# Start-up rework: first expert's Wo load moved to the GpSimd queue, x stages of slots 1 and 2 pulled forward, and a steady loop of four slots per trip

A Trainium2 kernel in raw Bass, reviewed for correctness before it was run.

## The reference

~~~python
import numpy as np
import jax
import jax.numpy as jnp
def _softmax(x, axis=-1):
    return jax.nn.softmax(x, axis=axis)
def _gelu(x):
    return jax.nn.gelu(x, approximate=True)
def _silu(x):
    return jax.nn.silu(x)
def _sigmoid(x):
    return jax.nn.sigmoid(x)
def _layernorm(x, axis=-1, eps=1e-05):
    m = jnp.mean(x, axis=axis, keepdims=True)
    v = jnp.var(x, axis=axis, keepdims=True)
    return (x - m) / jnp.sqrt(v + eps)
def _scatter_add(tgt, idx, src, axis=0):
    return tgt.at[idx].add(src)
def _segment_sum(src, seg, n):
    return jax.ops.segment_sum(src, seg, n)
kernel_name = 'mk_cond_seq_d2_seqx_r2_309a82'
def setup_inputs(seed: int=0):
    np.random.seed(seed)
    _w = jnp.asarray
    def _rec_inputs():
        import jax
        import jax.numpy as jnp
        _rk = jax.random.key(seed)
        x = -0.0002928 + 1 * jax.random.normal(jax.random.fold_in(_rk, 1), (128, 128, 512), jnp.float32)
        _lenS = 128 - jax.random.randint(jax.random.fold_in(_rk, 7), (128,), 0, max(1, 128 // 4) + 1, jnp.int32)
        _lenS2 = 128 - jax.random.randint(jax.random.fold_in(_rk, 8), (128,), 0, max(1, 128 // 4) + 1, jnp.int32)
        itok_B_0_7 = jax.random.randint(jax.random.fold_in(_rk, 11), (128,), 0, 8, jnp.int32)
        condB_theta = jax.random.uniform(jax.random.fold_in(_rk, 12), (128,), jnp.float32, 0.0, 0.983423)
        condB_phi = jax.random.uniform(jax.random.fold_in(_rk, 13), (128,), jnp.float32, 0.0, 0.961312)
        return (x, itok_B_0_7, condB_theta, condB_phi)
    x, itok_B_0_7, condB_theta, condB_phi = _rec_inputs()
    def _L0_cond_setup():
        import jax, jax.numpy as jnp
        import numpy as np
        E, H, I = (8, 512, 2048)
        B, S = (4, 512)
        LN_EPS = 1e-12
        key = jax.random.key(seed)
        ks = jax.random.split(key, 8)
        x = jax.random.normal(ks[0], (B, S, H), dtype=jnp.float32)
        expert_idx = jax.random.randint(ks[1], (B,), 0, E, dtype=jnp.int64)
        Wi = jax.random.normal(ks[2], (E, H, I), dtype=jnp.float32) * 0.02
        bi = jnp.zeros((E, I), dtype=jnp.float32)
        Wo = jax.random.normal(ks[3], (E, I, H), dtype=jnp.float32) * 0.02
        bo = jnp.zeros((E, H), dtype=jnp.float32)
        gamma = jnp.ones((E, H), dtype=jnp.float32)
        beta = jnp.zeros((E, H), dtype=jnp.float32)
        return {'input_tensor': x, 'expert_idx': expert_idx, 'Wi': Wi, 'bi': bi, 'Wo': Wo, 'bo': bo, 'gamma': gamma, 'beta': beta}
    _L0_cond_all = _L0_cond_setup()
    _L0_cond_in = {k: v for k, v in _L0_cond_all.items() if k in ('Wi', 'bi', 'Wo', 'bo', 'gamma', 'beta')}
    del _L0_cond_all
    def _L1_cond_setup():
        import jax, jax.numpy as jnp
        import numpy as np
        key = jax.random.key(seed)
        k1, k2, k3 = jax.random.split(key, 3)
        B, N, D = (16, 2048, 512)
        embeddings = jax.random.normal(k1, (B, N, D), dtype=jnp.float32)
        theta = jax.random.uniform(k2, (B,), dtype=jnp.float32)
        phi = jax.random.uniform(k3, (B,), dtype=jnp.float32)
        return {'embeddings': embeddings, 'theta': theta, 'phi': phi}
    _L1_cond_all = _L1_cond_setup()
    _L1_cond_in = {k: v for k, v in _L1_cond_all.items() if k in ()}
    del _L1_cond_all
    return {'x': x, 'itok_B_0_7': itok_B_0_7, 'condB_theta': condB_theta, 'condB_phi': condB_phi, 'L0_cond_Wi': _L0_cond_in['Wi'], 'L0_cond_bi': _L0_cond_in['bi'], 'L0_cond_Wo': _L0_cond_in['Wo'], 'L0_cond_bo': _L0_cond_in['bo'], 'L0_cond_gamma': _L0_cond_in['gamma'], 'L0_cond_beta': _L0_cond_in['beta']}
def reference(x, itok_B_0_7, condB_theta, condB_phi, L0_cond_Wi, L0_cond_bi, L0_cond_Wo, L0_cond_bo, L0_cond_gamma, L0_cond_beta):
    import jax
    import jax.numpy as jnp
    def _L0_cond_ref(input_tensor, expert_idx, Wi, bi, Wo, bo, gamma, beta):
        import jax, jax.numpy as jnp
        import numpy as np
        E, H, I = (8, 512, 2048)
        B, S = (4, 512)
        LN_EPS = 1e-12
        Wi_b = Wi[expert_idx]
        bi_b = bi[expert_idx]
        Wo_b = Wo[expert_idx]
        bo_b = bo[expert_idx]
        g_b = gamma[expert_idx]
        be_b = beta[expert_idx]
        h = jax.nn.gelu(jnp.einsum('bsh,bhi->bsi', input_tensor, Wi_b) + bi_b[:, None, :], approximate=False)
        o = jnp.einsum('bsi,bih->bsh', h, Wo_b) + bo_b[:, None, :]
        r = o + input_tensor
        mu = jnp.mean(r, axis=-1, keepdims=True)
        var = jnp.mean(jnp.square(r - mu), axis=-1, keepdims=True)
        y = (r - mu) * jax.lax.rsqrt(var + LN_EPS)
        return y * g_b[:, None, :] + be_b[:, None, :]
    def _L1_cond_ref(embeddings, theta, phi):
        import jax, jax.numpy as jnp
        import numpy as np
        B, N, D = embeddings.shape
        e = embeddings.reshape(B, N, D // 4, 4)
        ct = jnp.cos(theta)[:, None, None]
        st = jnp.sin(theta)[:, None, None]
        cp = jnp.cos(phi)[:, None, None]
        sp = jnp.sin(phi)[:, None, None]
        x0, x1, x2, x3 = (e[..., 0], e[..., 1], e[..., 2], e[..., 3])
        out = jnp.stack([x0 * ct + x1 * st, -x0 * st + x1 * ct, x2 * cp + x3 * sp, -x2 * sp + x3 * cp], axis=-1)
        return out.reshape(B, N, D)
    x = _L0_cond_ref(x, itok_B_0_7, L0_cond_Wi, L0_cond_bi, L0_cond_Wo, L0_cond_bo, L0_cond_gamma, L0_cond_beta)
    x = _L1_cond_ref(x, condB_theta, condB_phi)
    return x
_drawn_inputs = setup_inputs
def setup_inputs(seed=0):
    import zlib
    import numpy as np
    out = dict(_drawn_inputs(seed))
    spreads = {'L0_cond_bi': (0.0, 0.1),
     'L0_cond_bo': (0.0, 0.1),
     'L0_cond_gamma': (1.0, 0.2),
     'L0_cond_beta': (0.0, 0.1)}
    factors = {}
    for name, (base, spread) in spreads.items():
        noise = np.random.default_rng([zlib.crc32(name.encode()), seed]).standard_normal(out[name].shape)
        drawn = base * np.exp(spread * noise) if base else spread * noise
        out[name] = jnp.asarray(drawn.astype(out[name].dtype))
    for name, factor in factors.items():
        out[name] = (out[name] * factor).astype(out[name].dtype)
    return out
~~~

## The kernel before

This version passed the check below.

~~~python
import concourse.bass as bass
from concourse import mybir
from contextlib import ExitStack
F32 = mybir.dt.float32
F16 = mybir.dt.float16
I32 = mybir.dt.int32
ALU = mybir.AluOpType
ACT = mybir.ActivationFunctionType
AX = mybir.AxisListType
ADD_LANES = bass.bass_isa.ReduceOp.add
P = 128
BANK = 512
LN_EPS = 1e-12
EXP1 = 1 << 23
EXP2 = 1 << 24
SCALE, INVERSE, BOUND = 204, 50, 65
SCALE_F, INVERSE_F = 268, -14
TWO_PI_PARTS = (6.28125, 0.0019350051879882812, 3.0199159819567e-07)
TO_INTEGER = 1.5 * 2.0 ** 23
BELOW_PI = 3.1415925
class Steps:
    def __init__(self, engine, sem):
        self.engine, self.sem, self.n = engine, sem, 0
    def step(self, ins):
        ins.then_inc(self.sem, 1)
        self.n += 1
        self.engine.wait_ge(self.sem, self.n)
    def clear(self):
        self.engine.sem_clear(self.sem)
        self.n = 0
def expert_mlp_rotate_kernel(nc, x, itok, theta, phi, Wi, bi, Wo, bo, gamma, beta, out):
    S, T, H = x.shape
    E, _, I = Wi.shape
    KH, KI = H // P, I // P
    NB = I // BANK
    GC = KI // NB
    Q = 4
    QN = H * I // P // Q
    XB = 5
    assert T == P and S == P and H == BANK and E % 2 == 0 and NB == Q == KH
    ctx = ExitStack()
    with ctx:
        def sb(name, shape, dt=F32):
            return ctx.enter_context(nc.sbuf_tensor(name, shape, dt))
        def pb(name, shape, dt=F32):
            return ctx.enter_context(nc.psum_tensor(name, shape, dt))
        def sem(name):
            return ctx.enter_context(nc.semaphore(name))
        wi16 = sb("wi16", [P, 2, 2, KH, I], F16)
        wo16 = sb("wo16", [P, 2, 2, KI, H], F16)
        staged = sb("staged", [P, 2, QN])
        bi_all = sb("bi_all", [P, 2, I])
        bgb_all = sb("bgb_all", [P, 2, 3, H])
        h16 = sb("h16", [P, NB, 2, BANK], F16)
        hT16 = sb("hT16", [P, NB, 2, GC, P], F16)
        xbuf = sb("xbuf", [P, XB, H])
        x16 = sb("x16", [P, 2, H], F16)
        xT16 = sb("xT16", [P, 2, 2, KH, P], F16)
        y = sb("y", [P, H])
        rot = sb("rot", [P, S, 6])
        tab = sb("tab", [1, 3 * S + 2 * E + 1], I32)
        BATCH, RANK, BUF, EXPERT, BEFORE = 0, S, 2 * S, 3 * S, 3 * S + E
        tok = sb("tok", [P, 7])
        SS, SX, ZS, TM, TB = (tok[:, j:j + 1] for j in range(5))
        HSCALE = [tok[:, j:j + 1] for j in (5, 6)]
        inv = sb("inv", [P, XB, 2])
        ISX, ISH = range(2)
        ex = sb("ex", [P, 2, 4])
        IWI, AWI, NBI, IWO = range(4)
        wscale = sb("wscale", [P, 2])
        ln = sb("ln", [P, 16])
        consts = sb("consts", [P, 6], I32)
        pool_s = sb("pool_s", [P, 4])
        boot_ss = sb("boot_ss", [P, 2 * Q + 3])
        ones_m = sb("ones_m", [P, P])
        spare = sb("spare", [P, 1])
        z_ps = pb("z_ps", [P, NB, BANK])
        o_ps = pb("o_ps", [P, 2, BANK])
        r_ps = pb("r_ps", [P, H])
        boot_ps = pb("boot_ps", [P, BANK])
        hid = hT16[:].rearrange("p n a c t -> p (n a c t)").bitcast(F32)
        keys_i = hid[:, 0:129].bitcast(I32)
        iota_i = hid[:, 132:261].bitcast(I32)
        keys_e = hid[:, 264:393]
        keys_k = hid[:, 396:525]
        iota_f = hid[:, 528:657]
        less = hid[:, 660:788]
        onehot = hid[:, 792:920]
        onehot_r = hid[:, 924:924 + E]
        after_r = hid[:, 940:940 + E + 1]
        ones = hid[:, 960:961]
        cols = hid[:, 964:980]
        angle = hid[:, 980:1010]
        spread = hid[:, 1024:1024 + 4 * P]
        s_idx = sem("s_idx")
        s_angin = sem("s_angin")
        s_iota = sem("s_iota")
        s_pool = sem("s_pool")
        s_dve = sem("s_dve")
        s_act = sem("s_act")
        s_ang = sem("s_ang")
        s_sin = sem("s_sin")
        s_less = sem("s_less")
        s_rankp = sem("s_rankp")
        s_onehot = sem("s_onehot")
        s_tabp = sem("s_tabp")
        s_tables = sem("s_tables")
        s_braw = [sem(f"s_braw{i}") for i in range(2 * Q)]
        s_bsq = sem("s_bsq")
        s_bsqb = sem("s_bsqb")
        s_bsum = sem("s_bsum")
        s_bscale = sem("s_bscale")
        s_bhi = sem("s_bhi")
        s_blo = sem("s_blo")
        s_bg2 = sem("s_bg2")
        s_bias = [sem(f"s_bias{i}") for i in range(2)]
        s_bgb = [sem(f"s_bgb{i}") for i in range(2)]
        s_bbias = sem("s_bbias")
        s_bbgb = sem("s_bbgb")
        s_stage = [sem(f"s_stage{i}") for i in range(2)]
        s_wi = sem("s_wi")
        s_wo = sem("s_wo")
        s_x = [sem(f"s_x{i}") for i in range(2)]
        s_y = sem("s_y")
        s_sq = sem("s_sq")
        s_sx = sem("s_sx")
        s_xT = sem("s_xT")
        s_xhi = sem("s_xhi")
        s_xlo = sem("s_xlo")
        s_g1 = sem("s_g1")
        s_z = sem("s_z")
        s_free = sem("s_free")
        s_gelu = sem("s_gelu")
        s_hT = [sem(f"s_hT{i}") for i in range(NB)]
        s_hhi = sem("s_hhi")
        s_hlo = [sem(f"s_hlo{i}") for i in range(NB)]
        s_g2 = sem("s_g2")
        s_res = sem("s_res")
        s_ln = sem("s_ln")
        s_turn = sem("s_turn")
        s_done = sem("s_done")
        block = ctx.enter_context(nc.Block())
        def slot_value(engine, table, s, top, least=0):
            return engine.value_load(tab[0:1, bass.ds(s + table, 1)], min_val=least, max_val=top)
        def pipeline(engine, iteration):
            iteration(1, 1)
            iteration(2, 0)
            with engine.Fori(1, (S - 4) // 2) as i:
                iteration(i * 2 + 1, 1, True)
                iteration(i * 2 + 2, 0, True)
            for s in range(S - 3, S + 2):
                iteration(s, s % 2)
        def there(s, d, inner):
            return inner or 0 <= s + d < S
        def wi_quarter(e, q):
            return Wi[bass.ds(e, 1), q * P:(q + 1) * P, :].rearrange("e p n -> p (e n)")
        def wo_quarter(e, q):
            rows = slice(q * GC * P, (q + 1) * GC * P)
            return Wo[bass.ds(e, 1), rows, :].rearrange("e (c p) n -> p (e c) n", p=P)
        def by_rows(region):
            return region.rearrange("p (c n) -> p c n", n=H)
        def load_bi(queue, e, b, landed):
            queue.dma_start(bi_all[:, b, :], bi[bass.ds(e, 1), :].broadcast_to([P, I])).then_inc(landed, 16)
        def load_bgb(queue, e, b, landed):
            for j, v in enumerate((bo, gamma, beta)):
                queue.dma_start(bgb_all[:, b, j, :], v[bass.ds(e, 1), :].broadcast_to([P, H])).then_inc(landed, 16)
        @block.sync
        def _(sp):
            sp.dma_start(keys_i[:, 0:S], itok.partition_broadcast(P)).then_inc(s_idx, 16)
            sp.dma_start(keys_i[:, S:S + 1], itok.rearrange("(p o) -> p o", o=1)).then_inc(s_idx, 16)
            sp.dma_start(angle[:, 0:1], theta.rearrange("(p o) -> p o", o=1)).then_inc(s_angin, 16)
            sp.dma_start(angle[:, 1:2], phi.rearrange("(p o) -> p o", o=1)).then_inc(s_angin, 16)
            sp.wait_ge(s_tables, 1)
            e0 = slot_value(sp, EXPERT, 0, E - 1)
            raw = wi16[:, 1].rearrange("p a k n -> p (a k n)").bitcast(F32)
            for q in range(Q):
                sp.dma_start(raw[:, q * QN:(q + 1) * QN], wi_quarter(e0, q)).then_inc(s_braw[q], 16)
            load_bi(sp, e0, 0, s_bbias)
            raw = wo16[:, 1].rearrange("p a k n -> p (a k n)").bitcast(F32)
            for q in range(Q):
                sp.dma_start(by_rows(raw[:, q * QN:(q + 1) * QN]), wo_quarter(e0, q)).then_inc(s_braw[Q + q], 16)
            load_bgb(sp, e0, 0, s_bbgb)
            def transpose_x(k):
                sp.wait_ge(s_xlo, 1)
                sp.sem_clear(s_xlo)
                sp.dma_start_transpose(xT16[:, k].rearrange("p a k t -> p (a k) t"),
                                       x16[:].rearrange("p a n -> p (a n)")).then_inc(s_xT, 16)
            def transpose_h(n):
                sp.wait_ge(s_hlo[n], 1)
                sp.sem_clear(s_hlo[n])
                sp.dma_start_transpose(hT16[:, n].rearrange("p a c t -> p (a c) t"),
                                       h16[:, n].rearrange("p a t -> p (a t)")).then_inc(s_hT[n], 16)
            def iteration(s, k, inner=False):
                if there(s, -1, inner):
                    transpose_h(NB - 1)
                if there(s, 1, inner):
                    transpose_x(1 - k)
                if there(s, 0, inner):
                    for n in range(NB - 1):
                        if not inner and s == 1:
                            sp.wait_ge(s_bg2, n + 1)
                        transpose_h(n)
            iteration(-1, 1)
            iteration(0, 0)
            pipeline(sp, iteration)
        @block.gpsimd
        def _(pool):
            g = nc.gpsimd
            chain = Steps(pool, s_pool)
            g.iota(iota_i[:, 0:S], [[1, S]], base=0, channel_multiplier=0)
            g.iota(iota_i[:, S:S + 1], [[1, 1]], base=0, channel_multiplier=1)
            for j, c in enumerate((EXP2, EXP1, SCALE * EXP1, INVERSE * EXP1, (INVERSE + 30) * EXP1,
                                   BOUND * EXP1)):
                g.memset(consts[:, j:j + 1], c)
            g.memset(ones_m[:], 1.0).then_inc(s_iota, 1)
            def scale_of(ss, scale_out, outs, chain):
                c = consts
                chain.step(g.tensor_tensor(pool_s[:, 1:2].bitcast(I32), ss.bitcast(I32), c[:, 0:1], ALU.divide))
                chain.step(g.tensor_tensor(pool_s[:, 2:3].bitcast(I32), pool_s[:, 1:2].bitcast(I32), c[:, 1:2], ALU.mult))
                t = pool_s[:, 2:3].bitcast(I32)
                if scale_out is not None:
                    chain.step(g.tensor_tensor(scale_out.bitcast(I32), c[:, 2:3], t, ALU.subtract))
                for o, j in outs:
                    chain.step(g.tensor_tensor(o.bitcast(I32), t, c[:, j:j + 1], ALU.add))
            def scales(what, ss, b, chain):
                col = lambda k: ex[:, b, k:k + 1]
                if what == "wi":
                    scale_of(ss, wscale[:, 0:1], [(col(IWI), 3), (col(AWI), 4)], chain)
                elif what == "wo":
                    scale_of(ss, wscale[:, 1:2], [(col(IWO), 3)], chain)
                else:
                    scale_of(ss, None, [(col(NBI), 5)], chain)
            PIECE = 512
            def fold(acc):
                w = QN // 2
                while w:
                    chain.step(g.tensor_tensor(acc[:, 0:w], acc[:, 0:w], acc[:, w:2 * w], ALU.add))
                    w //= 2
                return acc[:, 0:1]
            def split(hi, lo, raw, scale):
                chain.step(g.tensor_scalar(hi, raw, scale, 1.0, ALU.mult, ALU.mult))
                chain.step(g.tensor_scalar(raw, raw, scale, 1.0, ALU.mult, ALU.mult))
                chain.step(g.tensor_tensor(lo, raw, hi, ALU.subtract))
            pool.wait_ge(s_blo, 2 * Q)
            g.engine_nop().then_inc(s_wo, 1)
            def rank(r, b):
                chain.clear()
                boot = r == 1
                e = slot_value(pool, EXPERT, r, E - 1)
                before = None if boot else slot_value(pool, BEFORE, r - 1, S, 1)
                def stage(j):
                    m, q = j // (2 * Q), j % Q
                    to = staged[:, j % 2, :]
                    if m == 0:
                        pool.dma_start(to, wi_quarter(e, q)).then_inc(s_stage[j % 2], 16)
                    else:
                        pool.dma_start(by_rows(to), wo_quarter(e, q)).then_inc(s_stage[j % 2], 16)
                def quarter(j):
                    pool.wait_ge(s_stage[j % 2], ((r - 1) * 2 * Q + j // 2 + 1) * 16)
                    return staged[:, j % 2, :]
                def used(j):
                    if j + 2 < 4 * Q:
                        stage(j + 2)
                stage(0)
                stage(1)
                j = 0
                for m, w in enumerate((wi16, wo16)):
                    hi = w[:, b, 0].rearrange("p k n -> p (k n)")
                    lo = w[:, b, 1].rearrange("p k n -> p (k n)")
                    room = lo.bitcast(F32)
                    acc, sq = room[:, 0:QN], room[:, QN:2 * QN]
                    for q in range(Q):
                        raw = quarter(j)
                        if j == 0 and not boot:
                            pool.wait_ge(s_res, before)
                        if j == 2 * Q and not boot:
                            pool.wait_ge(s_ln, before)
                        for at in range(0, QN, PIECE):
                            p = slice(at, at + PIECE)
                            to = (acc if q == 0 else sq)[:, p]
                            chain.step(g.tensor_tensor(to, raw[:, p], raw[:, p], ALU.mult))
                            if q:
                                chain.step(g.tensor_tensor(acc[:, p], acc[:, p], sq[:, p], ALU.add))
                        used(j)
                        if j == 0:
                            load_bi(pool, e, b, s_bias[b])
                        if j == 2 * Q:
                            load_bgb(pool, e, b, s_bgb[b])
                        j += 1
                    fold(acc)
                    chain.step(g.partition_all_reduce(pool_s[:, 0:1], acc[:, 0:1], P, ADD_LANES))
                    scales(("wi", "wo")[m], pool_s[:, 0:1], b, chain)
                    if m == 0:
                        pool.wait_ge(s_bias[b], (r + 1) // 2 * 16)
                        chain.step(g.tensor_tensor(acc, bi_all[:, b, :], bi_all[:, b, :], ALU.mult))
                        fold(acc)
                        scales("bi", acc[:, 0:1], b, chain)
                    for q in range(Q):
                        raw = quarter(j)
                        for at in range(0, QN, PIECE):
                            p, o = slice(at, at + PIECE), slice(q * QN + at, q * QN + at + PIECE)
                            split(hi[:, o], lo[:, o], raw[:, p], wscale[:, m:m + 1])
                        used(j)
                        j += 1
                    if m == 1:
                        pool.wait_ge(s_bgb[b], (r + 1) // 2 * 48)
                    g.engine_nop().then_inc((s_wi, s_wo)[m], 1)
            for r in range(1, E):
                rank(r, r % 2)
        @block.scalar
        def _(act):
            a = nc.scalar
            chain = Steps(act, s_act)
            def load_x(s, k, b):
                act.dma_start(xbuf[:, bass.ds(s % XB, 1), :].rearrange("p a n -> p (a n)"),
                              x[bass.ds(b, 1), :, :].rearrange("a t n -> t (a n)")).then_inc(s_x[k], 16)
            def x_of(s):
                return xbuf[:, bass.ds(s % XB, 1), :].rearrange("p a n -> p (a n)")
            def fetch_x(s, k):
                b = slot_value(act, BATCH, s, S - 1)
                if not isinstance(s, int) or s >= XB:
                    act.wait_ge(s_res, s - XB + 1)
                load_x(s, k, b)
            def sum_x(s, k):
                act.wait_ge(s_x[k], 16)
                act.sem_clear(s_x[k])
                a.activation(boot_ps[:], x_of(s), ACT.Square, accum_out=SS).then_inc(s_sq, 1)
            def hi_x(s):
                act.wait_ge(s_sx, 1)
                act.sem_clear(s_sx)
                a.activation(x16[:, 0, :], x_of(s), ACT.Copy, scale=SX).then_inc(s_xhi, 1)
            def gelu_bank(s, k, n):
                bank = z_ps[:, n, :]
                act.wait_ge(s_z, s * NB + n + 1)
                a.activation(bank, bank, ACT.Gelu).then_inc(s_gelu, 1)
                act.wait_ge(s_gelu, s * NB + n + 1)
                if not isinstance(s, int) or s >= 1:
                    act.wait_ge(s_hT[n], s * 16)
                a.activation(h16[:, n, 0, :], bank, ACT.Copy, scale=HSCALE[k]).then_inc(s_hhi, 1)
            half = lambda ap, j: ap.rearrange("p (d f) -> p d f", f=4)[:, :, 2 * j:2 * j + 2]
            def turn_own(s):
                for j in range(2):
                    last = a.activation(half(y[:], j), half(r_ps[:], j), ACT.Copy,
                                        scale=rot[:, bass.ds(s, 1), j:j + 1].rearrange("p a n -> p (a n)"))
                last.then_inc(s_turn, 1)
            def store(s):
                b = slot_value(act, BATCH, s, S - 1)
                act.wait_ge(s_done, s + 1)
                act.dma_start(out[bass.ds(b, 1), :, :].rearrange("a t n -> t (a n)"), y[:]).then_inc(s_y, 16)
            def iteration(s, k, inner=False):
                ahead, here, last = there(s, 1, inner), there(s, 0, inner), there(s, -2, inner)
                if ahead:
                    act.wait_ge(s_xT, (s + 1) * 16)
                if here:
                    gelu_bank(s, k, 0)
                if ahead:
                    hi_x(s + 1)
                if there(s, -3, inner):
                    store(s - 3)
                if here:
                    gelu_bank(s, k, 1)
                if there(s, 2, inner):
                    fetch_x(s + 2, k)
                if there(s, -3, inner):
                    act.wait_ge(s_y, (s - 2) * 16)
                if here:
                    gelu_bank(s, k, 2)
                elif last:
                    act.wait_ge(s_ln, s - 1)
                if last:
                    turn_own(s - 2)
                if here:
                    gelu_bank(s, k, 3)
                if there(s, 2, inner):
                    sum_x(s + 2, k)
            raws = [w[:, 1].rearrange("p a k n -> p (a k n)").bitcast(F32) for w in (wi16, wo16)]
            his = [w[:, 0, 0].rearrange("p k n -> p (k n)") for w in (wi16, wo16)]
            drop = his[1].bitcast(F32)[:, 0:QN]
            def squares(m, q):
                act.wait_ge(s_braw[m * Q + q], 16)
                n = m * Q + q
                chain.step(a.activation(drop, raws[m][:, q * QN:(q + 1) * QN], ACT.Square,
                                        accum_out=boot_ss[:, n:n + 1]))
                a.nop().then_inc(s_bsq, 1)
            def bias_squares():
                act.wait_ge(s_bbias, 16)
                for h in range(2):
                    chain.step(a.activation(drop[:, 0:I // 2], bi_all[:, 0, h * I // 2:(h + 1) * I // 2], ACT.Square,
                                            accum_out=boot_ss[:, 2 * Q + 1 + h:2 * Q + 2 + h]))
                a.nop().then_inc(s_bsqb, 1)
            def hi_parts(m):
                act.wait_ge(s_bscale, m + 1)
                for q in range(Q):
                    c = slice(q * QN, (q + 1) * QN)
                    a.activation(his[m][:, c], raws[m][:, c], ACT.Copy,
                                 scale=wscale[:, m:m + 1]).then_inc(s_bhi, 1)
            act.wait_ge(s_tables, 1)
            load_x(0, 0, slot_value(act, BATCH, 0, S - 1))
            act.wait_ge(s_ang, 1)
            a.activation(angle[:, 20:24], angle[:, 16:20], ACT.Sin).then_inc(s_sin, 1)
            squares(0, 0)
            act.wait_ge(s_tables, 2)
            sum_x(0, 0)
            squares(0, 1)
            fetch_x(1, 1)
            hi_x(0)
            squares(0, 2)
            squares(0, 3)
            chain.step(a.activation(spare[:], boot_ss[:, 0:1], ACT.Gelu))
            bias_squares()
            hi_parts(0)
            sum_x(1, 1)
            for q in range(Q):
                squares(1, q)
            iteration(0, 0)
            hi_parts(1)
            pipeline(act, iteration)
            store(S - 1)
            act.wait_ge(s_y, 16 * S)
        @block.vector
        def _(dve):
            v = nc.vector
            chain = Steps(dve, s_dve)
            step = chain.step
            step(v.memset(ones, 1.0))
            dve.wait_ge(s_idx, 32)
            dve.wait_ge(s_iota, 1)
            step(v.tensor_copy(keys_e, keys_i))
            step(v.tensor_copy(iota_f, iota_i))
            step(v.tensor_scalar(keys_k, keys_e, 0.0, float(E), ALU.is_lt, ALU.mult))
            step(v.tensor_tensor(keys_e, keys_e, keys_k, ALU.add))
            step(v.tensor_scalar(keys_e, keys_e, 0.0, E - 1.0, ALU.max, ALU.min))
            step(v.scalar_tensor_tensor(out=keys_k, in0=keys_e, scalar=float(S), in1=iota_f, op0=ALU.mult, op1=ALU.add))
            least = cols[0:1, 5:7].bitcast(I32)
            step(v.tensor_reduce(cols[0:1, 5:6], keys_k[0:1, 0:S], AX.X, ALU.min))
            step(v.tensor_copy(least[:, 1:2], cols[0:1, 5:6]))
            step(v.tensor_scalar(tab[0:1, EXPERT:EXPERT + 1], least[:, 1:2], S.bit_length() - 1, None, ALU.logical_shift_right))
            v.tensor_scalar(tab[0:1, BATCH:BATCH + 1], least[:, 1:2], S - 1, None, ALU.bitwise_and).then_inc(s_tables, 1)
            dve.wait_ge(s_angin, 32)
            turns, r = angle[:, 4:6], angle[:, 8:10]
            step(v.tensor_scalar(turns, angle[:, 0:2], 1.0 / 6.283185307179586, TO_INTEGER, ALU.mult, ALU.add))
            step(v.tensor_scalar(turns, turns, -TO_INTEGER, None, ALU.add))
            step(v.tensor_copy(r, angle[:, 0:2]))
            for part in TWO_PI_PARTS:
                step(v.scalar_tensor_tensor(out=r, in0=turns, scalar=-part, in1=r, op0=ALU.mult, op1=ALU.add))
            step(v.tensor_scalar(angle[:, 18:20], r, BELOW_PI, -BELOW_PI, ALU.min, ALU.max))
            step(v.scalar_tensor_tensor(out=r, in0=angle[:, 18:20], scalar=-1.0, in1=angle[:, 18:20],
                                        op0=ALU.mult, op1=ALU.max))
            v.tensor_scalar(angle[:, 16:18], r, -1.0, 1.5707963267948966, ALU.mult, ALU.add).then_inc(s_ang, 1)
            pos, start, first, rank, fe = (cols[:, j:j + 1] for j in range(5))
            e_col, k_col, i_col = keys_e[:, S:S + 1], keys_k[:, S:S + 1], iota_f[:, S:S + 1]
            step(v.tensor_scalar(less, keys_k[:, 0:S], k_col, None, ALU.is_lt))
            step(v.reduce_sum(pos, less, AX.X))
            step(v.tensor_scalar(less, keys_e[:, 0:S], e_col, None, ALU.is_lt))
            step(v.reduce_sum(start, less, AX.X))
            step(v.tensor_tensor(first, pos, start, ALU.is_equal))
            step(v.tensor_tensor(fe, first, e_col, ALU.mult))
            step(v.tensor_scalar(onehot, iota_f[:, 0:S], pos, None, ALU.is_equal))
            v.tensor_scalar(less, keys_e[:, 0:S], e_col, None, ALU.is_gt).then_inc(s_less, 1)
            dve.wait_ge(s_rankp, 1)
            step(v.tensor_copy(rank, boot_ps[:, 0:1]))
            step(v.tensor_scalar(onehot_r, iota_f[:, 0:E], rank, None, ALU.is_equal))
            step(v.tensor_scalar(after_r, iota_f[:, 0:E + 1], rank, None, ALU.is_gt))
            v.engine_nop().then_inc(s_onehot, 1)
            dve.wait_ge(s_tabp, 1)
            v.tensor_copy(tab[0:1, BATCH + 1:BATCH + S], boot_ps[0:1, 1:S])
            v.tensor_copy(tab[0:1, EXPERT + 1:EXPERT + E], boot_ps[0:1, 2 * S + 1:2 * S + E])
            v.tensor_copy(tab[0:1, BEFORE:BEFORE + E + 1], boot_ps[0:1, 3 * S:3 * S + E + 1])
            step(v.tensor_copy(tab[0:1, RANK:RANK + S], boot_ps[0:1, S:2 * S]))
            step(v.tensor_scalar(tab[0:1, BUF:BUF + S], tab[0:1, RANK:RANK + S], 1, None, ALU.bitwise_and))
            v.engine_nop().then_inc(s_tables, 1)
            def row(tile, b, cols=slice(None)):
                cols = cols if isinstance(cols, tuple) else (cols,)
                return tile[(slice(None), bass.ds(b, 1), *cols)].rearrange("p a n -> p (a n)")
            def as_int(ap):
                return ap.bitcast(I32)
            def scale_x(s):
                dve.wait_ge(s_sq, s + 1)
                if not isinstance(s, int) or s >= 1:
                    dve.wait_ge(s_xhi, s)
                step(v.tensor_scalar(as_int(TM), as_int(SS), 24, None, ALU.logical_shift_right))
                step(v.tensor_scalar(as_int(row(inv, s % XB, slice(ISX, ISX + 1))), as_int(TM),
                                     float(EXP1), float(INVERSE * EXP1), ALU.mult, ALU.add))
                step(v.tensor_scalar(as_int(SX), as_int(TM), float(-EXP1), float(SCALE * EXP1),
                                     ALU.mult, ALU.add))
                v.engine_nop().then_inc(s_sx, 1)
            def scale_h(s, k, b):
                isx = row(inv, s % XB, slice(ISX, ISX + 1))
                ish = row(inv, s % XB, slice(ISH, ISH + 1))
                of = lambda k: row(ex, b, slice(k, k + 1))
                step(v.tensor_scalar(TB, isx, of(AWI), of(NBI), ALU.mult, ALU.add))
                step(v.tensor_scalar(as_int(TM), as_int(TB), 23, None, ALU.logical_shift_right))
                step(v.tensor_scalar(as_int(HSCALE[k]), as_int(TM), float(-EXP1), float(SCALE_F * EXP1), ALU.mult, ALU.add))
                step(v.tensor_scalar(as_int(ish), as_int(TM), float(EXP1), float(INVERSE_F * EXP1), ALU.mult, ALU.add))
                step(v.tensor_scalar(ZS, isx, of(IWI), None, ALU.mult))
            def z_bank(s, n, b):
                dve.wait_ge(s_g1, s * NB + n + 1)
                hb = slice(n * BANK, (n + 1) * BANK)
                v.scalar_tensor_tensor(out=z_ps[:, n, :], in0=z_ps[:, n, :], scalar=ZS,
                                       in1=row(bi_all, b, hb), op0=ALU.mult, op1=ALU.add).then_inc(s_z, 1)
            def lo_x(s):
                dve.wait_ge(s_xhi, s + 1)
                v.scalar_tensor_tensor(out=x16[:, 1, :], in0=row(xbuf, s % XB), scalar=SX, in1=x16[:, 0, :],
                                       op0=ALU.mult, op1=ALU.subtract).then_inc(s_xlo, 1)
            def lo_group(s, k, n):
                dve.wait_ge(s_hhi, s * NB + n + 1)
                v.scalar_tensor_tensor(out=h16[:, n, 1, :], in0=z_ps[:, n, :], scalar=HSCALE[k], in1=h16[:, n, 0, :],
                                       op0=ALU.mult, op1=ALU.subtract).then_inc(s_hlo[n], 1)
                v.engine_nop().then_inc(s_free, 1)
            os, mean, var, t, rstd = ln[:, 0:1], ln[:, 1:2], ln[:, 2:3], ln[:, 3:4], ln[:, 4:5]
            def residual(s, k, b):
                dve.wait_ge(s_g2, s + 1)
                step(v.tensor_scalar(os, row(inv, s % XB, slice(ISH, ISH + 1)), row(ex, b, slice(IWO, IWO + 1)), None, ALU.mult))
                v.scalar_tensor_tensor(out=r_ps[:], in0=o_ps[:, k, :], scalar=os, in1=row(xbuf, s % XB),
                                       op0=ALU.mult, op1=ALU.add).then_inc(s_res, 1)
            def moments(s, b):
                dve.wait_ge(s_res, s + 1)
                step(v.tensor_tensor(r_ps[:], r_ps[:], row(bgb_all, b, (0, slice(None))), ALU.add))
                step(v.bn_stats(ln[:, 8:14], r_ps[:]))
                step(v.bn_aggr(ln[:, 1:3], ln[:, 8:14]))
                step(v.tensor_scalar(var, var, LN_EPS, None, ALU.add))
            def root():
                step(v.tensor_scalar(as_int(t), as_int(var), 1, None, ALU.logical_shift_right))
                step(v.tensor_scalar(as_int(rstd), as_int(t), -1.0, float(0x5F1FFFF9), ALU.mult, ALU.add))
                step(v.tensor_scalar(t, rstd, rstd, var, ALU.mult, ALU.mult))
                step(v.tensor_scalar(t, t, -0.703952253, 0.703952253 * 2.38924456, ALU.mult, ALU.add))
                step(v.tensor_scalar(rstd, rstd, t, None, ALU.mult))
                step(v.tensor_scalar(t, rstd, rstd, var, ALU.mult, ALU.mult))
                step(v.tensor_scalar(os, t, 0.375, -1.25, ALU.mult, ALU.add))
                step(v.tensor_scalar(t, t, os, 1.875, ALU.mult, ALU.add))
                step(v.tensor_scalar(rstd, rstd, t, None, ALU.mult))
            def normalise(s, b):
                step(v.scalar_tensor_tensor(out=r_ps[:], in0=r_ps[:], scalar=mean, in1=row(bgb_all, b, (1, slice(None))),
                                            op0=ALU.subtract, op1=ALU.mult))
                v.scalar_tensor_tensor(out=r_ps[:], in0=r_ps[:], scalar=rstd, in1=row(bgb_all, b, (2, slice(None))),
                                       op0=ALU.mult, op1=ALU.add).then_inc(s_ln, 1)
            def rotate(s):
                every = lambda ap, j: ap.rearrange("p (d f) -> p f d", f=4)[:, j, :]
                dve.wait_ge(s_turn, s + 1)
                for to, of, sine in ((0, 1, 2), (1, 0, 3), (2, 3, 4), (3, 2, 5)):
                    last = v.scalar_tensor_tensor(out=every(y[:], to), in0=every(r_ps[:], of),
                                                  scalar=row(rot, s, slice(sine, sine + 1)),
                                                  in1=every(y[:], to), op0=ALU.mult, op1=ALU.add)
                last.then_inc(s_done, 1)
            def iteration(s, k, inner=False):
                chain.clear()
                ahead, here = there(s, 1, inner), there(s, 0, inner)
                back, last = there(s, -1, inner), there(s, -2, inner)
                b = r = b2 = None
                if here and not inner and s == 0:
                    b, r = 0, 0
                elif here:
                    b, r = slot_value(dve, BUF, s, 1), slot_value(dve, RANK, s, E - 1)
                if ahead:
                    scale_x(s + 1)
                if last:
                    b2 = slot_value(dve, BUF, s - 2, 1)
                    residual(s - 2, k, b2)
                if here:
                    dve.wait_ge(s_wi, r + 1)
                    scale_h(s, k, b)
                    z_bank(s, 0, b)
                if back and (inner or s > 1):
                    lo_group(s - 1, 1 - k, NB - 1)
                if ahead:
                    lo_x(s + 1)
                if last:
                    moments(s - 2, b2)
                if here:
                    z_bank(s, 1, b)
                    lo_group(s, k, 0)
                if last:
                    root()
                    normalise(s - 2, b2)
                if here:
                    z_bank(s, 2, b)
                    lo_group(s, k, 1)
                    z_bank(s, 3, b)
                    lo_group(s, k, 2)
                if last:
                    rotate(s - 2)
            raws = [w[:, 1].rearrange("p a k n -> p (a k n)").bitcast(F32) for w in (wi16, wo16)]
            his = [w[:, 0, 0].rearrange("p k n -> p (k n)") for w in (wi16, wo16)]
            los = [w[:, 0, 1].rearrange("p k n -> p (k n)") for w in (wi16, wo16)]
            def exponent(ss):
                step(v.tensor_scalar(as_int(TM), as_int(ss), 24, None, ALU.logical_shift_right))
            def matrix_scale(m):
                dve.wait_ge(s_bsum, m + 1)
                total = boot_ss[:, 2 * Q:2 * Q + 1]
                step(v.reduce_sum(total, r_ps[:, m * Q:(m + 1) * Q], AX.X))
                exponent(total)
                v.tensor_scalar(as_int(wscale[:, m:m + 1]), as_int(TM), float(-EXP1), float(SCALE * EXP1),
                                ALU.mult, ALU.add).then_inc(s_bscale, 1)
                for k, c in (((IWI, INVERSE), (AWI, INVERSE + 30)), ((IWO, INVERSE),))[m]:
                    step(v.tensor_scalar(as_int(ex[:, 0, k:k + 1]), as_int(TM), float(EXP1), float(c * EXP1),
                                         ALU.mult, ALU.add))
            def bias_scale():
                dve.wait_ge(s_bsqb, 1)
                total = boot_ss[:, 2 * Q:2 * Q + 1]
                step(v.reduce_sum(total, boot_ss[:, 2 * Q + 1:2 * Q + 3], AX.X))
                exponent(total)
                step(v.tensor_scalar(as_int(ex[:, 0, NBI:NBI + 1]), as_int(TM), float(EXP1), float(BOUND * EXP1),
                                     ALU.mult, ALU.add))
            def lo_parts(m):
                dve.wait_ge(s_bscale, m + 1)
                for q in range(Q):
                    c = slice(q * QN, (q + 1) * QN)
                    dve.wait_ge(s_bhi, m * Q + q + 1)
                    v.scalar_tensor_tensor(out=los[m][:, c], in0=raws[m][:, c], scalar=wscale[:, m:m + 1],
                                           in1=his[m][:, c], op0=ALU.mult, op1=ALU.subtract).then_inc(s_blo, 1)
            dve.wait_ge(s_sin, 1)
            for j in range(4):
                step(v.tensor_copy(spread[:, j * P:(j + 1) * P], angle[:, 20 + j:21 + j].to_broadcast([P, P])))
            v.engine_nop().then_inc(s_onehot, 1)
            scale_x(0)
            lo_x(0)
            dve.wait_ge(s_tabp, 2)
            for col, src, sign in ((0, 0, 1), (1, 1, 1), (2, 2, 1), (3, 2, -1), (4, 3, 1), (5, 3, -1)):
                step(v.tensor_scalar(rot[:, :, col], o_ps[:, 0, src * S:(src + 1) * S], float(sign), None, ALU.mult))
            matrix_scale(0)
            lo_parts(0)
            v.engine_nop().then_inc(s_wi, 1)
            bias_scale()
            iteration(0, 0)
            lo_group(0, 0, NB - 1)
            matrix_scale(1)
            lo_parts(1)
            dve.wait_ge(s_bbgb, 48)
            pipeline(dve, iteration)
        @block.tensor
        def _(pe):
            t = nc.tensor
            fe, first, rank = cols[:, 4:5], cols[:, 2:3], cols[:, 3:4]
            pe.wait_ge(s_less, 1)
            t.matmul(boot_ps[:, 0:1], less, first, start=True, stop=True).then_inc(s_rankp, 1)
            pe.wait_ge(s_onehot, 1)
            t.matmul(boot_ps[0:1, 0:S], iota_f[:, S:S + 1], onehot, start=True, stop=True)
            t.matmul(boot_ps[0:1, S:2 * S], rank, onehot, start=True, stop=True)
            t.matmul(boot_ps[0:1, 2 * S:2 * S + E], fe, onehot_r, start=True, stop=True)
            t.matmul(boot_ps[0:1, 3 * S:3 * S + E + 1], ones, after_r, start=True, stop=True).then_inc(s_tabp, 1)
            pe.wait_ge(s_tables, 2)
            PASSES = ((1, 0), (0, 1), (0, 0))
            def first_product_by_quarters():
                for k in range(KH):
                    pe.wait_ge(s_blo, k + 1)
                    for n in range(NB):
                        cs = slice(n * BANK, (n + 1) * BANK)
                        for a, w in PASSES:
                            last = t.matmul(z_ps[:, n, :], xT16[:, 0, a, k, :], wi16[:, 0, w, k, cs],
                                            start=(k == 0 and (a, w) == PASSES[0]),
                                            stop=(k == KH - 1 and (a, w) == PASSES[-1]))
                        if k == KH - 1:
                            last.then_inc(s_g1, 1)
            def first_product(s, j, n, b):
                pe.wait_ge(s_free, (s - 1) * NB + n + 1)
                cs = slice(n * BANK, (n + 1) * BANK)
                for k in range(KH):
                    for a, w in PASSES:
                        last = t.matmul(z_ps[:, n, :], xT16[:, j, a, k, :], wi16[:, bass.ds(b, 1), w, k, cs],
                                        start=(k == 0 and (a, w) == PASSES[0]),
                                        stop=(k == KH - 1 and (a, w) == PASSES[-1]))
                last.then_inc(s_g1, 1)
            def second_product(s, j, n, b):
                pe.wait_ge(s_hT[n], (s + 1) * 16)
                for c in range(GC):
                    for a, w in PASSES:
                        last = t.matmul(o_ps[:, j, :], hT16[:, n, a, c, :], wo16[:, bass.ds(b, 1), w, n * GC + c, :],
                                        start=(n == 0 and c == 0 and (a, w) == PASSES[0]),
                                        stop=(n == NB - 1 and c == GC - 1 and (a, w) == PASSES[-1]))
                if n == NB - 1:
                    last.then_inc(s_g2, 1)
                return last
            def iteration(s, k, inner=False):
                back, here = there(s, -1, inner), there(s, 0, inner)
                b = b1 = r1 = None
                if back:
                    b1, r1 = slot_value(pe, BUF, s - 1, 1), slot_value(pe, RANK, s - 1, E - 1)
                if here:
                    b, r = slot_value(pe, BUF, s, 1), slot_value(pe, RANK, s, E - 1)
                    pe.wait_ge(s_xT, (s + 1) * 16)
                    pe.wait_ge(s_wi, r + 1)
                for n in range(NB):
                    if here:
                        first_product(s, k, n, b)
                    if back and n == 0:
                        pe.wait_ge(s_wo, r1 + 1)
                        if inner or s >= 3:
                            pe.wait_ge(s_res, s - 2)
                    if back:
                        second_product(s - 1, 1 - k, n, b1)
            def first_iteration():
                b, r = slot_value(pe, BUF, 1, 1), slot_value(pe, RANK, 1, E - 1)
                pe.wait_ge(s_xT, 32)
                pe.wait_ge(s_wi, r + 1)
                for n in range(NB):
                    first_product(1, 1, n, b)
                for n in range(NB):
                    pe.wait_ge(s_blo, Q + n + 1)
                    last = second_product(0, 0, n, 0)
                    if n < NB - 1:
                        last.then_inc(s_bg2, 1)
            def column_sums(m):
                pe.wait_ge(s_bsq, (m + 1) * Q)
                t.matmul(r_ps[:, m * Q:(m + 1) * Q], ones_m[:], boot_ss[:, m * Q:(m + 1) * Q],
                         start=True, stop=True).then_inc(s_bsum, 1)
            pe.wait_ge(s_onehot, 2)
            for j in range(4):
                last = t.matmul(o_ps[:, 0, j * S:(j + 1) * S], spread[:, j * P:(j + 1) * P], onehot, start=True, stop=True)
            last.then_inc(s_tabp, 1)
            column_sums(0)
            pe.wait_ge(s_xT, 16)
            first_product_by_quarters()
            column_sums(1)
            pipeline(pe, lambda s, k, inner=False: first_iteration() if not inner and s == 1 else iteration(s, k, inner))
_INS = ["x", "itok_B_0_7", "condB_theta", "condB_phi", "L0_cond_Wi", "L0_cond_bi", "L0_cond_Wo",
        "L0_cond_bo", "L0_cond_gamma", "L0_cond_beta"]
def kernel(**inputs):
    import numpy as np
    import concourse.bacc as bacc
    from concourse import mybir as mb
    from concourse.bass_utils import run_bass_kernel_spmd
    nc = bacc.Bacc("TRN2", target_bir_lowering=False, num_devices=1,
                   dynamic_dma_scratch_size=1024)
    arrays, args = {}, []
    for name in _INS:
        a = np.ascontiguousarray(inputs[name])
        arrays[f"in_{name}"] = a
        args.append(nc.dram_tensor(f"in_{name}", a.shape, mb.dt.from_np(a.dtype), kind="ExternalInput").ap())
    shape = arrays["in_x"].shape
    args.append(nc.dram_tensor("out", shape, mb.dt.float32, kind="ExternalOutput").ap())
    expert_mlp_rotate_kernel(nc, *args)
    result = run_bass_kernel_spmd(nc, [arrays], core_ids=[0])
    return result.results[0]["out"]
~~~

## The change

The change shortens the start-up of the sorted-by-expert MLP pipeline. The first expert's Wo quarters and its bo/gamma/beta rows are issued from the otherwise idle GpSimd queue once the Wi quarters have landed, so SP is free for the x transposes. The scaling, splitting and transposing of x for slots 1 and 2 run between the weight-preparation steps, and the Gelu table is warmed right after the Sin. The steady loop handles four slots per back edge instead of two.

~~~diff
--- before.py
+++ after.py
@@ -144,12 +144,12 @@
             return engine.value_load(tab[0:1, bass.ds(s + table, 1)], min_val=least, max_val=top)
         def pipeline(engine, iteration):
             iteration(1, 1)
             iteration(2, 0)
-            with engine.Fori(1, (S - 4) // 2) as i:
-                iteration(i * 2 + 1, 1, True)
-                iteration(i * 2 + 2, 0, True)
-            for s in range(S - 3, S + 2):
+            with engine.Fori(0, (S - 8) // 4) as i:
+                for j in range(4):
+                    iteration(i * 4 + (3 + j), (1 + j) % 2, True)
+            for s in range(3 + (S - 8) // 4 * 4, S + 2):
                 iteration(s, s % 2)
         def there(s, d, inner):
             return inner or 0 <= s + d < S
         def wi_quarter(e, q):
@@ -175,12 +175,8 @@
             raw = wi16[:, 1].rearrange("p a k n -> p (a k n)").bitcast(F32)
             for q in range(Q):
                 sp.dma_start(raw[:, q * QN:(q + 1) * QN], wi_quarter(e0, q)).then_inc(s_braw[q], 16)
             load_bi(sp, e0, 0, s_bbias)
-            raw = wo16[:, 1].rearrange("p a k n -> p (a k n)").bitcast(F32)
-            for q in range(Q):
-                sp.dma_start(by_rows(raw[:, q * QN:(q + 1) * QN]), wo_quarter(e0, q)).then_inc(s_braw[Q + q], 16)
-            load_bgb(sp, e0, 0, s_bbgb)
             def transpose_x(k):
                 sp.wait_ge(s_xlo, 1)
                 sp.sem_clear(s_xlo)
                 sp.dma_start_transpose(xT16[:, k].rearrange("p a k t -> p (a k) t"),
@@ -240,8 +236,14 @@
             def split(hi, lo, raw, scale):
                 chain.step(g.tensor_scalar(hi, raw, scale, 1.0, ALU.mult, ALU.mult))
                 chain.step(g.tensor_scalar(raw, raw, scale, 1.0, ALU.mult, ALU.mult))
                 chain.step(g.tensor_tensor(lo, raw, hi, ALU.subtract))
+            e0 = slot_value(pool, EXPERT, 0, E - 1)
+            raw = wo16[:, 1].rearrange("p a k n -> p (a k n)").bitcast(F32)
+            pool.wait_ge(s_braw[Q - 1], 16)
+            for q in range(Q):
+                pool.dma_start(by_rows(raw[:, q * QN:(q + 1) * QN]), wo_quarter(e0, q)).then_inc(s_braw[Q + q], 16)
+            load_bgb(pool, e0, 0, s_bbgb)
             pool.wait_ge(s_blo, 2 * Q)
             g.engine_nop().then_inc(s_wo, 1)
             def rank(r, b):
                 chain.clear()
@@ -347,9 +349,9 @@
                 b = slot_value(act, BATCH, s, S - 1)
                 act.wait_ge(s_done, s + 1)
                 act.dma_start(out[bass.ds(b, 1), :, :].rearrange("a t n -> t (a n)"), y[:]).then_inc(s_y, 16)
             def iteration(s, k, inner=False):
-                ahead, here, last = there(s, 1, inner), there(s, 0, inner), there(s, -2, inner)
+                ahead, here, last = inner or 2 <= s < S - 1, there(s, 0, inner), there(s, -2, inner)
                 if ahead:
                     act.wait_ge(s_xT, (s + 1) * 16)
                 if here:
                     gelu_bank(s, k, 0)
@@ -397,23 +399,27 @@
             act.wait_ge(s_tables, 1)
             load_x(0, 0, slot_value(act, BATCH, 0, S - 1))
             act.wait_ge(s_ang, 1)
             a.activation(angle[:, 20:24], angle[:, 16:20], ACT.Sin).then_inc(s_sin, 1)
+            a.activation(spare[:], angle[:, 16:17], ACT.Gelu)
             squares(0, 0)
             act.wait_ge(s_tables, 2)
             sum_x(0, 0)
             squares(0, 1)
             fetch_x(1, 1)
             hi_x(0)
             squares(0, 2)
             squares(0, 3)
-            chain.step(a.activation(spare[:], boot_ss[:, 0:1], ACT.Gelu))
+            sum_x(1, 1)
+            hi_parts(0)
             bias_squares()
-            hi_parts(0)
-            sum_x(1, 1)
+            act.wait_ge(s_xT, 16)
+            hi_x(1)
             for q in range(Q):
                 squares(1, q)
             iteration(0, 0)
+            act.wait_ge(s_xT, 32)
+            hi_x(2)
             hi_parts(1)
             pipeline(act, iteration)
             store(S - 1)
             act.wait_ge(s_y, 16 * S)
@@ -543,9 +549,9 @@
                                                   in1=every(y[:], to), op0=ALU.mult, op1=ALU.add)
                 last.then_inc(s_done, 1)
             def iteration(s, k, inner=False):
                 chain.clear()
-                ahead, here = there(s, 1, inner), there(s, 0, inner)
+                ahead, here = inner or 2 <= s < S - 1, there(s, 0, inner)
                 back, last = there(s, -1, inner), there(s, -2, inner)
                 b = r = b2 = None
                 if here and not inner and s == 0:
                     b, r = 0, 0
@@ -600,11 +606,11 @@
                 step(v.reduce_sum(total, boot_ss[:, 2 * Q + 1:2 * Q + 3], AX.X))
                 exponent(total)
                 step(v.tensor_scalar(as_int(ex[:, 0, NBI:NBI + 1]), as_int(TM), float(EXP1), float(BOUND * EXP1),
                                      ALU.mult, ALU.add))
-            def lo_parts(m):
+            def lo_parts(m, quarters=range(Q)):
                 dve.wait_ge(s_bscale, m + 1)
-                for q in range(Q):
+                for q in quarters:
                     c = slice(q * QN, (q + 1) * QN)
                     dve.wait_ge(s_bhi, m * Q + q + 1)
                     v.scalar_tensor_tensor(out=los[m][:, c], in0=raws[m][:, c], scalar=wscale[:, m:m + 1],
                                            in1=his[m][:, c], op0=ALU.mult, op1=ALU.subtract).then_inc(s_blo, 1)
@@ -617,15 +623,20 @@
             dve.wait_ge(s_tabp, 2)
             for col, src, sign in ((0, 0, 1), (1, 1, 1), (2, 2, 1), (3, 2, -1), (4, 3, 1), (5, 3, -1)):
                 step(v.tensor_scalar(rot[:, :, col], o_ps[:, 0, src * S:(src + 1) * S], float(sign), None, ALU.mult))
             matrix_scale(0)
+            scale_x(1)
             lo_parts(0)
             v.engine_nop().then_inc(s_wi, 1)
             bias_scale()
+            lo_x(1)
             iteration(0, 0)
             lo_group(0, 0, NB - 1)
+            scale_x(2)
             matrix_scale(1)
-            lo_parts(1)
+            lo_parts(1, range(2))
+            lo_x(2)
+            lo_parts(1, range(2, Q))
             dve.wait_ge(s_bbgb, 48)
             pipeline(dve, iteration)
         @block.tensor
         def _(pe):
~~~

## The check

The check is the build for the chip, then a run in the instruction-level simulator with its race detector on. The run must end, and the outputs must be finite and agree with the reference within bounds. The ways it can end:

A. it passes
B. a data race: two accesses to the same memory (SBUF, PSUM or DRAM) that nothing orders, a PSUM bank conflict among them
C. a semaphore race: a wait that different increments can meet, or an increment or clear that is not ordered with a wait and can change what the wait sees
D. deadlock or hang: instructions wait on each other for ever, whether the build finds the cycle, the simulator stops, or the run times out
E. NaN or inf turns up in an output or on the way
F. wrong values: finite, but they differ from the reference by more than the check allows
G. a read of memory that was never written or still holds another tile's data, or an access out of bounds
H. the build refuses the kernel: no space, an operand or instruction that the hardware rules do not allow, or a check of the builder such as low-precision accumulation
I. the chip stops the program with an error

## The review, before the run

**Loop cover.** `Fori(0, (S - 8) // 4)` makes 30 trips of four slots, s = 3..122. The static tail starts at 3 + 120 = 123 and ends at 129. Every slot appears once, and `(1 + j) % 2` gives k = 1, 0, 1, 0, which matches s % 2. The largest inner look-ahead is s + 2 = 124 and the smallest look-back is s − 3 = 0, so `inner=True` is valid. Safe.

**x chain.**
- `hi_x`, `scale_x` and `lo_x` for slots 1 and 2 now run in the prologue, and `2 <= s < S - 1` removes them from iterations 0 and 1. Slots 0..127 are still each covered once.
- SS: `sum_x(1, 1)` follows `hi_x(0)`, which waited for `scale_x(0)`. `sum_x(2, 0)` follows `hi_x(1)`. Safe.
- `s_sx`: `scale_x(1)` waits `s_xhi` >= 1 and `scale_x(2)` waits >= 2. Each comes after ACT's previous clear.
- x16: `hi_x(1)` waits `s_xT` 16 and `hi_x(2)` waits 32, so the transposes have finished reading. `s_xlo` is cleared by SP before those counts exist.
- xT16[:, 0]: `transpose_x(2)` needs `lo_x(2)`. DVE issues that after `z_bank(0, 3)` waited `s_g1` >= 4, so PE has finished product 0. Safe.

**Deadlock.** DVE `scale_x(1)` needs `sum_x(1, 1)`, which ACT now runs before `hi_parts(0)`. `bias_scale` needs `bias_squares`, which follows `hi_parts(0)` and waits only for DMA and its own chain. `lo_x(1)` needs `hi_x(1)`, which needs `s_xT` 16 and `s_sx`. `hi_x(2)` needs `scale_x(2)`, and `hi_parts(1)` needs `matrix_scale(1)`. DVE reaches each in the matching order. No cycle found.

**Early Gelu.** It reads `angle[:, 16:17]` after the Sin, and writes only `spare`. The region is reused by `transpose_h(1)`, which follows later ACT completions. Safe.

**Wo buffers.** Pool fills `wo16[:, 1]`, and `s_braw[Q + q]` gates the ACT readers. Rank 1 reuses the region only after `s_blo` 2Q. `s_bbgb` still reaches 48. Seven back-to-back software-generated DMAs with a small descriptor scratch are heavier than before, but each has a form that `stage` and `load_bgb` already use.

**Pool's table read: least trust.** The new lines are
`e0 = slot_value(pool, EXPERT, 0, E - 1)`
and, only afterwards,
`pool.wait_ge(s_braw[Q - 1], 16)`.

`slot_value` is a `value_load` from `tab[0:1, 3*S]`. DVE writes that word with `v.tensor_scalar(tab[0:1, EXPERT:EXPERT + 1], ...)`, and publishes it through the next instruction's `.then_inc(s_tables, 1)`. SP and ACT wait `s_tables` >= 1 before their loads. Pool has waited for nothing: its earlier work is two iotas and the memsets ending in `.then_inc(s_iota, 1)`.

DVE itself waits for that `s_iota` and for two index DMAs (`s_idx` 32). It then runs about nine chained steps before it writes EXPERT. The edge therefore runs Pool to DVE only, and it ends at the memset, before the load. The load and the DVE write are unordered.

The Trainium skill's architecture page says engines run their own streams and meet only through semaphores, so nothing implicit helps. The `s_braw[Q - 1]` wait would have been enough transitively, since SP's Wi DMA follows `s_tables`. It stands after the load, though, and cannot order it. In the old code Pool's first table load followed `s_blo` 2Q, which was safe.

In time the load comes first and takes a never-written word, so `e0` is not a valid expert. Pool then parks at `s_braw[Q - 1]`, while DVE writes the word that Pool read without order. That conflicting write happens before any Wo DMA can use the bad index. A race report is therefore the likeliest first failure. A check on uninitialised or out-of-range values at the load would report it first instead.

Chances: A 4%, B 47%, C 2%, D 3%, E 2%, F 3%, G 32%, H 3%, I 4%.

Forecast: B

## The result

The version read memory that it had not written, or went out of bounds.

~~~text
RuntimeError: Attempt to read data for sbuf tensor tab (id: 18) accessed memory that's uninitialized
~~~

## The repair

A later version passed the same check. Against the failing version:

~~~diff
--- before.py
+++ after.py
@@ -237,6 +237,7 @@
                 chain.step(g.tensor_scalar(hi, raw, scale, 1.0, ALU.mult, ALU.mult))
                 chain.step(g.tensor_scalar(raw, raw, scale, 1.0, ALU.mult, ALU.mult))
                 chain.step(g.tensor_tensor(lo, raw, hi, ALU.subtract))
+            pool.wait_ge(s_tables, 1)
             e0 = slot_value(pool, EXPERT, 0, E - 1)
             raw = wo16[:, 1].rearrange("p a k n -> p (a k n)").bitcast(F32)
             pool.wait_ge(s_braw[Q - 1], 16)
~~~

## Why

The change gives the GpSimd queue a job that SP had: loading the first expert's Wo quarters. The load needs the expert number, which Pool now reads for itself:

`e0 = slot_value(pool, EXPERT, 0, E - 1)`

`slot_value` is a `value_load` of `tab[0:1, bass.ds(s + table, 1)]`, here the single word at `EXPERT`. Only one instruction writes that word, and it is on DVE: `step(v.tensor_scalar(tab[0:1, EXPERT:EXPERT + 1], ...`. The next DVE instruction publishes it with `.then_inc(s_tables, 1)`.

SP and ACT both execute `wait_ge(s_tables, 1)` before their first table load. SP's wait used to cover the Wo load as well. The moved lines took the load to another engine, and the wait stayed behind on SP.

The order of events in time can be expected from the code, and the run bears it out:

- Before the load, Pool issues two iotas, six `consts` memsets and the `ones_m` memset that increments `s_iota`. The definitions of `scale_of`, `scales`, `fold` and `split` emit nothing, and Pool has no wait up to this point.
- DVE must pass `dve.wait_ge(s_idx, 32)`, two DMAs, and `dve.wait_ge(s_iota, 1)`. It then runs eight chained steps, each waiting for its own completion, before it writes `EXPERT`.
- Pool therefore reaches the load while the word is still unwritten. The read is the first faulty event, and the simulator stops there: "Attempt to read data for sbuf tensor tab (id: 18) accessed memory that's uninitialized".

The next wait, `pool.wait_ge(s_braw[Q - 1], 16)`, stands after the load and cannot order it. In the version before the change, Pool's first table load was inside `rank(1, 1)`, after `pool.wait_ge(s_blo, 2 * Q)`. DVE's eighth `s_blo` increment comes after both `s_tables` increments in its program order, so that load was safe.

The repair is one line, `pool.wait_ge(s_tables, 1)`, directly above the load. The chained step makes DVE wait for the `EXPERT` write before it issues the `BATCH` write that carries the increment, so a count of 1 means that the word has landed. The second `s_tables` increment cannot stand in for the first, because the same engine issues it later. This is a cure and does not merely silence the check: it adds the missing producer-to-consumer edge, and `e0` becomes the real expert number.

The repaired version differs in that line alone and passes. So the four-slot loop, the early x stages, the early Gelu and the later Wo DMAs have nothing to do with the failure. Moving the existing `s_braw[Q - 1]` wait above the load should order it too, since SP issues that DMA after its own `s_tables` wait; not run.

The message names the tensor but no engine or instruction. The one-line repair identifies the reader. The run does not show whether the race detector would also have reported the pair, because it stopped first.

## On a chip

Yes, by the code and the skill's architecture page, which says that engines run independently and synchronise only through semaphores. Pool would most likely pick up whatever the word held before and use it to index the Wo, bo, gamma and beta loads for the first expert, giving wrong weights or an address outside those tensors unless that word happened to hold the right expert. No chip run is shown, nor what `value_load` does there with a value outside its bounds.

## The review in hindsight

The review named the cause exactly: Pool's table load with no `s_tables` wait in front of it. It chose B (47%) over G (32%), and the result was G.

The step that went wrong is "That conflicting write happens before any Wo DMA can use the bad index. A race report is therefore the likeliest first failure." It compared the DVE write with the later use of the bad index. The event to compare with was the load itself. Two sentences earlier the review says that "the load comes first and takes a never-written word". A race report needs the second access, and that one lies behind two index DMAs and eight chained DVE steps. An uninitialised read needs only the first access.

The review raised such a check as an alternative, "would report it first instead", without settling it. The code alone showed the likely order of the two accesses in time: `dve.wait_ge(s_iota, 1)` holds DVE until Pool's last instruction before the load, and nothing holds Pool.

## What to carry to other kernels

When work moves from one engine's queue to another, list every value it reads, register loads from on-chip tables included, and check that the new engine itself waits for each producer before the read. A wait that stands after the load orders nothing for it, even if it would have been enough one line earlier. When an unordered pair is a first write and a read, work out which access comes first in time: if it is the read, expect an uninitialised read to be reported before the race.
